# A change to a kernel

A Trainium2 kernel in raw Bass. Each change is traced through the code before it is run; then its result is given, and at the end why.

## The inputs

From the reference program:

~~~python
kernel_name = 'mk_seq_preln_d1_jaxref_r4_8678d0'
_drawn_inputs = setup_inputs
def setup_inputs(seed: int=0):
    np.random.seed(seed)
    _w = jnp.asarray
    def _L0_attn_setup():
        import math
        import jax, jax.numpy as jnp
        import numpy as np
        N_HEADS = 8
        EPS = 1e-05
        key = jax.random.key(seed)
        ks = jax.random.split(key, 5)
        B, L, D = (4, 512, 256)
        w_scale = 0.02
        return {'x': jax.random.normal(ks[0], (B, L, D), dtype=jnp.float32), 'Wq': jax.random.normal(ks[1], (D, D), dtype=jnp.float32) * w_scale, 'Wk': jax.random.normal(ks[2], (D, D), dtype=jnp.float32) * w_scale, 'Wv': jax.random.normal(ks[3], (D, D), dtype=jnp.float32) * w_scale, 'Wo': jax.random.normal(ks[4], (D, D), dtype=jnp.float32) * w_scale, 'gn_weight': jnp.ones((D,), dtype=jnp.float32), 'gn_bias': jnp.zeros((D,), dtype=jnp.float32)}
    _L0_attn_in = _L0_attn_setup()
    def _L0_ffn_setup():
        import jax, jax.numpy as jnp
        import numpy as np
        MAX_VAL = 100.0
        key = jax.random.key(seed)
        k1, k2, k3 = jax.random.split(key, 3)
        B, S, D_IN, D_OUT = (4, 2048, 256, 256)
        x = jax.random.normal(k1, (B, S, D_IN), dtype=jnp.float32)
        weights = jax.random.normal(k2, (D_OUT, D_IN), dtype=jnp.float32)
        scale = jnp.ones((D_OUT,), dtype=jnp.float32)
        bias = jax.random.normal(k3, (D_OUT,), dtype=jnp.float32)
        return {'x': x, 'weights': weights, 'scale': scale, 'bias': bias}
    _L0_ffn_in = _L0_ffn_setup()
    _d = {'L0_attn_x': _L0_attn_in['x'], 'L0_attn_Wq': _L0_attn_in['Wq'], 'L0_attn_Wk': _L0_attn_in['Wk'], 'L0_attn_Wv': _L0_attn_in['Wv'], 'L0_attn_Wo': _L0_attn_in['Wo'], 'L0_attn_gn_weight': _L0_attn_in['gn_weight'], 'L0_attn_gn_bias': _L0_attn_in['gn_bias'], 'L0_ffn_weights': _L0_ffn_in['weights'], 'L0_ffn_scale': _L0_ffn_in['scale'], 'L0_ffn_bias': _L0_ffn_in['bias']}
    _x0 = _d['L0_attn_x']
    _d['L0_attn_x'] = jax.random.normal(jax.random.fold_in(jax.random.key(seed), 1), (8, 512, 256), dtype=_x0.dtype)
    del _x0
    return _d
def setup_inputs(seed=0):
    import zlib
    import numpy as np
    out = dict(_drawn_inputs(seed))
    spreads = {'L0_attn_gn_weight': (1.0, 0.2),
     'L0_attn_gn_bias': (0.0, 0.298),
     'L0_ffn_scale': (1.0, 0.2)}
    factors = {}
    for name, (base, spread) in spreads.items():
        noise = np.random.default_rng([zlib.crc32(name.encode()), seed]).standard_normal(out[name].shape)
        drawn = base * np.exp(spread * noise) if base else spread * noise
        out[name] = jnp.asarray(drawn.astype(out[name].dtype))
    for name, factor in factors.items():
        out[name] = (out[name] * factor).astype(out[name].dtype)
    return out
~~~

## The kernel

This version passes the check below.

~~~python
from contextlib import ExitStack
import numpy as np
import concourse.bass as bass
from concourse import mybir
F32 = mybir.dt.float32
F16 = mybir.dt.float16
ALU = mybir.AluOpType
ACT = mybir.ActivationFunctionType
P = 128
B = 8
L = 512
D = 256
H = 8
DH = D // H
KC = D // P
HG = P // DH
NT = L // P
EPS = 1e-5
MAX_VAL = 100.0
class Seq:
    def __init__(self, offset, turn=None):
        self.offset, self.turn = offset, turn
        self.parity = offset % 2
    def __add__(self, k):
        return Seq(self.offset + k, self.turn)
    def count(self, each, more=0):
        fixed = self.offset * each + more
        return fixed if self.turn is None else self.turn * (2 * each) + fixed
    def same_parity_count(self, each, more=0):
        fixed = self.offset // 2 * each + more
        return fixed if self.turn is None else self.turn * each + fixed
    def is_(self, n):
        return self.turn is None and self.offset == n
def build(nc, x, wq_n, wk_n, wv_n, wo_t, ffn_t, columns, decay_q, decay_k, squares, out):
    x_v = x.rearrange("b (j p) c -> b p j c", p=P)
    out_v = out.rearrange("b (j p) c -> b p j c", p=P)
    halves = lambda w: w.rearrange("(k p) n -> p k n", p=P)
    with ExitStack() as ctx:
        def sb(name, shape, dt=F32):
            return ctx.enter_context(nc.sbuf_tensor(name, shape, dt))
        def sem(name):
            return ctx.enter_context(nc.semaphore(name))
        wn = [sb(f"wn{m}", [P, KC, D]) for m in range(3)]
        rowmax = sb("rowmax", [P, 3, KC])
        rowinv = sb("rowinv", [P, 3, KC])
        unscale = sb("unscale", [P, 3, KC])
        unscale_v2 = sb("unscale_v2", [P, KC])
        wscaled = [sb(f"wscaled{m}", [P, KC, D]) for m in range(3)]
        w16 = [sb(f"w16_{m}", [P, 2, KC, D], F16) for m in range(3)]
        w16T = [sb(f"w16T_{m}", [P, 2, KC, D], F16) for m in range(3)]
        ident16 = sb("ident16", [P, P], F16)
        wo = sb("wo", [P, KC, D])
        woscaled = sb("woscaled", [P, KC, D])
        wo16 = sb("wo16", [P, 2, KC, D], F16)
        reach = sb("reach", [P, 4])
        reach_all = sb("reach_all", [P, 2])
        reach_inv = sb("reach_inv", [P, 2])
        gn_abs = sb("gn_abs", [P, 2, KC])
        gn_cols = sb("gn_cols", [P, 2, KC])
        out_scale = sb("out_scale", [P, 1])
        wf = sb("wf", [P, KC, D])
        wpos = sb("wpos", [P, KC, D])
        wsign = sb("wsign", [P, KC, D], F16)
        cols = sb("cols", [P, 4, KC])
        dq = sb("dq", [P, KC, L])
        dk = sb("dk", [P, KC, L])
        sq = sb("sq", [P, 4, P])
        ident, causal, same_head, head_avg = (sq[:, n, :] for n in range(4))
        neg_half = sb("neg_half", [P, NT])
        dve_gate, pool_gate = sb("dve_gate", [P, 1]), sb("pool_gate", [P, 1])
        xs = [sb(f"xs{p}", [P, NT, D]) for p in range(2)]
        st1 = sb("st1", [P, NT, 6])
        mv1 = sb("mv1", [P, NT, 2])
        nm1 = sb("nm1", [P, NT])
        ve1 = sb("ve1", [P, NT])
        rs1 = sb("rs1", [P, NT])
        xn = sb("xn", [P, NT, D])
        xh = sb("xh", [P, KC, L], F16)
        xl = sb("xl", [P, KC, L], F16)
        qT = sb("qT", [P, KC, L])
        kT = sb("kT", [P, KC, L])
        ktok = sb("ktok", [P, NT, D])
        v = sb("v", [P, NT, D])
        probs = [sb(f"probs{p}", [P, HG, P]) for p in range(2)]
        state = [sb(f"state{p}", [P, KC, P]) for p in range(2)]
        gst = sb("gst", [P, KC, 6])
        gmv = sb("gmv", [P, KC, 2])
        gm = sb("gm", [P, KC])
        gv = sb("gv", [P, KC])
        gmean = sb("gmean", [P, KC])
        ga = sb("ga", [P, KC])
        gdev = sb("gdev", [P, KC])
        gdev2 = sb("gdev2", [P, KC])
        gz = sb("gz", [P, KC])
        gve = sb("gve", [P, KC])
        grs = sb("grs", [P, KC])
        gscale = sb("gscale", [P, KC])
        gms = sb("gms", [P, KC])
        gbias = sb("gbias", [P, KC])
        yn = sb("yn", [P, KC, L])
        yh = sb("yh", [P, KC, L], F16)
        yl = sb("yl", [P, KC, L], F16)
        x1 = [sb(f"x1_{p}", [P, NT, D]) for p in range(2)]
        st2 = sb("st2", [P, NT, 6])
        mv2 = sb("mv2", [P, NT, 2])
        nm2 = sb("nm2", [P, NT])
        ve2 = sb("ve2", [P, NT])
        rs2 = sb("rs2", [P, NT])
        nb2 = sb("nb2", [P, NT])
        xn2 = sb("xn2", [P, NT, D])
        hi = sb("hi", [P, KC, L], F16)
        lo = sb("lo", [P, KC, L], F16)
        fT = sb("fT", [P, KC, L])
        clipped = sb("clipped", [P, NT, D])
        res = [sb(f"res{p}", [P, NT, D]) for p in range(2)]
        ps = ctx.enter_context(nc.psum_tensor("ps", [P, 8, 512], F32))
        Y, STATE, MISC = 4, 6, 7
        w_in, squares_in = sem("w_in"), sem("squares_in")
        x_in = [sem(f"x_in{p}") for p in range(2)]
        stored = [sem(f"stored{p}") for p in range(2)]
        weight_in = [sem(f"weight_in{m}") for m in range(3)]
        set_up, w16_ok, wT_ps, wT_sb = sem("set_up"), sem("w16_ok"), sem("wT_ps"), sem("wT_sb")
        reach_ok, reach_max, wo_ok = sem("reach_ok"), sem("reach_max"), sem("wo_ok")
        xnT_ps, q_ps, k_ps, v_ps = sem("xnT_ps"), sem("q_ps"), sem("k_ps"), sem("v_ps")
        gn_ps, wo_ps, ktok_ps = sem("gn_ps"), sem("wo_ps"), sem("ktok_ps")
        scores_ps = sem("scores_ps")
        state_ps = sem("state_ps")
        y_ps = sem("y_ps")
        xn2T_ps, ffn_ps, back_ps = sem("xn2T_ps"), sem("ffn_ps"), sem("back_ps")
        aggr1, ln1_st = sem("aggr1"), sem("ln1_st")
        q_sb, k_sb = sem("q_sb"), sem("k_sb")
        gn_st = sem("gn_st")
        x1_sb = sem("x1_sb")
        aggr2, ln2_st = sem("aggr2"), sem("ln2_st")
        masked = sem("masked")
        state_sb = sem("state_sb")
        xl_sb, yh_sb, yl_sb = sem("xl_sb"), sem("yh_sb"), sem("yl_sb")
        lo_sb, clip_sb = sem("lo_sb"), sem("clip_sb")
        xh_sb, v_sb, yn_sb, ktok_sb = sem("xh_sb"), sem("v_sb"), sem("yn_sb"), sem("ktok_sb")
        hi_sb, fT_sb = sem("hi_sb"), sem("fT_sb")
        const_ok, x_copied = sem("const_ok"), sem("x_copied")
        rs1_ok, xn_ok, grs_ok, rs2_ok, nb2_ok, xn2_ok, res_ok = (
            sem(n) for n in ("rs1_ok", "xn_ok", "grs_ok", "rs2_ok", "nb2_ok", "xn2_ok", "res_ok"))
        xn2b_ok = sem("xn2b_ok")
        UNITS = NT * KC
        GN_STEPS = 16
        UNIT = 1024.0
        FITS = 2.0 ** 14
        FREE = 1
        N_W = 5 * 16
        def steps(eng, step):
            step(Seq(0), True)
            with eng.Fori(0, (B - 2) // 2) as r:
                odd = Seq(1, r)
                step(odd, True)
                step(odd + 1, True)
            step(Seq(B - 1), True, last=True)
            step(Seq(B), False, last=True)
        block = ctx.enter_context(nc.Block())
        @block.sync
        def _(sp):
            def load_x(s):
                if not s.is_(1):
                    sp.wait_ge(xn_ok, (s + -1).count(1))
                    sp.wait_ge(x_copied, (s + -1).count(1))
                sp.dma_start(xs[s.parity][:, :, :], x_v[s.count(1)]).then_inc(x_in[s.parity], 16)
            sp.dma_start(xs[0][:, :, :], x_v[0]).then_inc(x_in[0], 16)
            rows = lambda w: w.rearrange("(g p) n -> p g n", p=P)
            sp.dma_start(wn[0][:, :, :], rows(wq_n)).then_inc(weight_in[0], 16)
            sp.dma_start(sq[:, :, :], squares.rearrange("n p m -> p n m")).then_inc(squares_in, 16)
            sp.dma_start(wn[1][:, :, :], rows(wk_n)).then_inc(weight_in[1], 16)
            sp.dma_start(wn[2][:, :, :], rows(wv_n)).then_inc(weight_in[2], 16)
            for sbuf, dram in ((dq, halves(decay_q)), (dk, halves(decay_k)), (cols, columns),
                               (wo, halves(wo_t)), (wf, halves(ffn_t))):
                sp.dma_start(sbuf[:, :, :], dram).then_inc(w_in, 16)
            sp.dma_start(xs[1][:, :, :], x_v[1]).then_inc(x_in[1], 16)
            def step(cur, has_cur, last=False):
                if cur.is_(0):
                    return
                if not last:
                    load_x(cur + 1)
                prev = cur + -1
                sp.wait_ge(res_ok, prev.count(1, 1 + FREE))
                sp.dma_start(out_v[prev.count(1)], res[prev.parity][:, :, :]).then_inc(stored[prev.parity], 16)
            steps(sp, step)
            for p in range(2):
                sp.wait_ge(stored[p], 16 * (B // 2) + FREE)
        @block.tensor
        def _(pe):
            def xn_transposes(s, kc):
                if kc == 0:
                    pe.wait_ge(xn_ok, s.count(1, 1))
                else:
                    pe.wait_ge(xl_sb, s.count(2, 1))
                for j in range(NT):
                    mm = pe.transpose(ps[:, STATE, j * P:(j + 1) * P], xn[:, j, kc * P:(kc + 1) * P], ident)
                mm.then_inc(xnT_ps, 1)
            PARTS = ((0, 0), (0, 1), (1, 0))
            def project_qk(s, m, bank, done, g):
                for kc in range(KC):
                    if m == 0 and g == 0:
                        pe.wait_ge(xl_sb, s.count(2, kc + 1))
                    for n, (pw, px) in enumerate(PARTS):
                        mm = pe.matmul(ps[:, bank + g, :], w16T[m][:, pw, kc, g * P:(g + 1) * P],
                                       (xh, xl)[px][:, kc, :], start=(kc == 0 and n == 0),
                                       stop=(kc == KC - 1 and n == len(PARTS) - 1))
                mm.then_inc(done, 1)
            def project_v(s, half):
                bank = (MISC, STATE)[half]
                for j in range(2):
                    t, n = 2 * half + j, 0
                    for px, pw in PARTS:
                        for kc in range(KC):
                            mm = pe.matmul(ps[:, bank, j * D:(j + 1) * D], (xh, xl)[px][:, kc, t * P:(t + 1) * P],
                                           w16T[2][:, pw, kc, :], start=(n == 0), stop=(n == 3 * KC - 1))
                            n += 1
                mm.then_inc(v_ps, 1)
            def out_projection(s, half):
                for j in range(2):
                    t, n = 2 * half + j, 0
                    for py, pw in PARTS:
                        for kc in range(KC):
                            mm = pe.matmul(ps[:, Y + half, j * D:(j + 1) * D], (yh, yl)[py][:, kc, t * P:(t + 1) * P],
                                           wo16[:, pw, kc, :], start=(n == 0), stop=(n == 3 * KC - 1))
                            n += 1
                mm.then_inc(wo_ps, 1)
            def k_transposes(s, half):
                for j in range(2):
                    c = 2 * half + j
                    for g in range(KC):
                        mm = pe.transpose(ps[:, 2 + half, j * D + g * P:j * D + (g + 1) * P],
                                          kT[:, g, c * P:(c + 1) * P], ident)
                mm.then_inc(ktok_ps, 1)
            def scores(s, u):
                c, g = divmod(u, KC)
                for h in range(HG):
                    rows = slice(h * DH, (h + 1) * DH)
                    mm = pe.matmul(ps[:, h, 0:P], kT[rows, g, c * P:(c + 1) * P], qT[rows, g, c * P:(c + 1) * P],
                                   start=True, stop=True)
                mm.then_inc(scores_ps, 1)
            def update_state(s, c):
                if c == 0:
                    pe.wait_ge(v_sb, s.count(2, 2))
                    pe.wait_ge(ktok_sb, s.count(2, 1))
                else:
                    pe.wait_ge(state_sb, s.count(3, c))
                for g in range(KC):
                    mm = pe.matmul(ps[:, STATE, g * P:(g + 1) * P], ktok[:, c, g * P:(g + 1) * P],
                                   v[:, c, g * P:(g + 1) * P], start=(c == 0 and g == 0), stop=(c == NT - 2),
                                   skip_group_check=True)
                mm.then_inc(state_ps, 1)
            def outputs(s, u):
                c, g = divmod(u, KC)
                ys = ps[:, Y + g, c * P:(c + 1) * P]
                if c:
                    if g == 0:
                        pe.wait_ge(state_sb, s.count(3, c))
                    pe.matmul(ys, state[(c - 1) % 2][:, g, :], qT[:, g, c * P:(c + 1) * P],
                              start=True, stop=False, skip_group_check=True)
                for h in range(HG):
                    mm = pe.matmul(ps[h * DH:(h + 1) * DH, Y + g, c * P:(c + 1) * P],
                                   v[:, c, g * P + h * DH:g * P + (h + 1) * DH], probs[u % 2][:, h, :],
                                   start=(c == 0), stop=True, skip_group_check=True)
                if c == NT - 1:
                    mm.then_inc(y_ps, 1)
            def xn2_transposes(s, kc):
                if kc == 0:
                    pe.wait_ge(xn2_ok, s.count(1, 1 + FREE))
                    pe.wait_ge(xn2b_ok, s.count(1, 1))
                for j in range(NT):
                    mm = pe.transpose(ps[:, MISC, j * P:(j + 1) * P], xn2[:, j, kc * P:(kc + 1) * P], ident)
                mm.then_inc(xn2T_ps, 1)
            def ffn(s, o):
                n = 0
                for part in (hi, lo):
                    for kc in range(KC):
                        mm = pe.matmul(ps[:, MISC, :], wsign[:, kc, o * P:(o + 1) * P], part[:, kc, :],
                                       start=(n == 0), stop=(n == 2 * KC - 1))
                        n += 1
                mm.then_inc(ffn_ps, 1)
            def back_transposes(s, half):
                for j in range(2):
                    t = 2 * half + j
                    for o in range(KC):
                        mm = pe.transpose(ps[:, MISC, j * D + o * P:j * D + (o + 1) * P],
                                          fT[:, o, t * P:(t + 1) * P], ident)
                mm.then_inc(back_ps, 1)
            def second_half(s, n):
                if n == 0:
                    xn2_transposes(s, 0)
                elif n == 1:
                    pe.wait_ge(lo_sb, s.count(2, 1))
                    xn2_transposes(s, 1)
                elif n == 2:
                    pe.wait_ge(lo_sb, s.count(2, 2))
                    ffn(s, 0)
                elif n == 3:
                    pe.wait_ge(fT_sb, s.count(2, 1))
                    ffn(s, 1)
                elif n == 4:
                    pe.wait_ge(fT_sb, s.count(2, 2))
                    back_transposes(s, 0)
                elif n == 5:
                    pe.wait_ge(clip_sb, s.count(2, 1 + FREE))
                    back_transposes(s, 1)
            def step(cur, has_cur, last=False):
                has_prev = not cur.is_(0)
                prev = cur + -1
                if has_cur:
                    project_qk(cur, 0, 0, q_ps, 1)
                if has_prev:
                    pe.wait_ge(gn_st, prev.count(GN_STEPS, 6))
                    pe.matmul(ps[:, STATE, 0:KC], head_avg, gm[:, :], start=True, stop=True).then_inc(gn_ps, 1)
                if has_cur:
                    project_qk(cur, 1, 2, k_ps, 0)
                if has_prev:
                    pe.wait_ge(gn_st, prev.count(GN_STEPS, 10))
                    pe.matmul(ps[:, STATE, 0:KC], head_avg, gz[:, :], start=True, stop=True).then_inc(gn_ps, 1)
                if has_cur:
                    project_qk(cur, 1, 2, k_ps, 1)
                    if has_prev and not cur.is_(1):
                        pe.wait_ge(clip_sb, prev.count(2, FREE))
                    project_v(cur, 0)
                    if has_prev:
                        pe.wait_ge(gn_st, prev.count(GN_STEPS, 11))
                    project_v(cur, 1)
                    pe.wait_ge(k_sb, cur.count(2, 2))
                    for half in range(2):
                        k_transposes(cur, half)
                if has_prev:
                    if cur.is_(1):
                        pe.wait_ge(wo_ok, 1)
                    pe.wait_ge(yl_sb, prev.count(2, 2))
                    out_projection(prev, 0)
                if has_cur:
                    pe.wait_ge(q_sb, cur.count(2, 2))
                    pe.wait_ge(ktok_sb, cur.count(2, 2))
                    scores(cur, 0)
                if has_prev:
                    out_projection(prev, 1)
                if not has_cur:
                    pe.wait_ge(clip_sb, prev.count(2, FREE))
                    for n in range(6):
                        second_half(prev, n)
                    return
                update_state(cur, 0)
                for u in range(UNITS):
                    c, g = divmod(u, KC)
                    pe.wait_ge(masked, cur.count(UNITS, u + 1))
                    if u + 1 < UNITS:
                        scores(cur, u + 1)
                    if has_prev and c == 0:
                        pe.wait_ge(x1_sb, prev.count(2, 1 + g))
                    outputs(cur, u)
                    if g == 0 and 0 < c < NT - 1:
                        update_state(cur, c)
                    if u == 7 and not last:
                        project_qk(cur + 1, 0, 0, q_ps, 0)
                    if u >= 2 and has_prev:
                        second_half(prev, u - 2)
                    if u in (5, 6) and not last:
                        if u == 5:
                            pe.wait_ge(state_sb, cur.count(3, 3))
                        xn_transposes(cur + 1, u - 5)
            pe.wait_ge(squares_in, 16)
            for m in range(3):
                pe.wait_ge(w16_ok, m + 1)
                bank = ps[:, m, :].bitcast(F16).rearrange("p (h k d) -> p h k d", h=2, k=KC)
                for part in range(2):
                    for kc in range(KC):
                        for g in range(KC):
                            mm = pe.transpose(bank[:, part, kc, g * P:(g + 1) * P],
                                              w16[m][:, part, g, kc * P:(kc + 1) * P], ident16[:, :])
                mm.then_inc(wT_ps, 1)
                if m == 0:
                    for kc in range(KC):
                        xn_transposes(Seq(0), kc)
            pe.wait_ge(wT_sb, 3)
            project_qk(Seq(0), 0, 0, q_ps, 0)
            steps(pe, step)
        @block.vector
        def _(dve):
            def ln_tile(j, src, st, aggr):
                dve.bn_stats(st[:, j, :], src[:, j, :]).then_inc(aggr, 1)
            def ln_sums(s, st, mv, nm, ve, aggr, done):
                dve.wait_ge(aggr, s.count(2 * NT, NT))
                dve.memset(dve_gate[:, :], 0.0)
                for j in range(NT):
                    dve.bn_aggr(mv[:, j, :], st[:, j, :]).then_inc(aggr, 1)
                dve.wait_ge(aggr, s.count(2 * NT, 2 * NT))
                dve.tensor_scalar(ve[:, :], mv[:, :, 1], EPS, None, ALU.add).then_inc(done, 1)
                dve.tensor_scalar(nm[:, :], mv[:, :, 0], -1.0, None, ALU.mult).then_inc(done, 1)
            def ln1_tiles(s, tiles):
                if 0 in tiles:
                    dve.wait_ge(x_in[s.parity], s.same_parity_count(16, 16))
                    if not s.is_(0):
                        dve.wait_ge(xn_ok, s.count(1))
                for j in tiles:
                    ln_tile(j, xs[s.parity], st1, aggr1)
            def ln1_sums(s):
                ln_sums(s, st1, mv1, nm1, ve1, aggr1, ln1_st)
            def ln2_tile(s, j):
                dve.wait_ge(x1_sb, s.count(2, 1 + j // 2))
                if j == 0 and not s.is_(0):
                    dve.wait_ge(xn2_ok, s.count(1, FREE))
                    dve.wait_ge(xn2T_ps, s.count(2, FREE))
                ln_tile(j, x1[s.parity], st2, aggr2)
            def ln2_sums(s):
                ln_sums(s, st2, mv2, nm2, ve2, aggr2, ln2_st)
            def decayed(s, g, bank, seen, table, dst, done):
                dve.wait_ge(seen, s.count(2, g + 1))
                dve.tensor_tensor(dst[:, g, :], ps[:, bank + g, :], table[:, g, :], ALU.mult).then_inc(done, 1)
            def gn_row(s, g):
                dve.wait_ge(y_ps, s.count(2, g + 1))
                dve.bn_stats(gst[:, g, :], ps[:, Y + g, :]).then_inc(gn_st, 1)
            def gn_rows(s):
                dve.wait_ge(gn_st, s.count(GN_STEPS, 2))
                dve.memset(dve_gate[:, :], 0.0)
                for g in range(KC):
                    dve.bn_aggr(gmv[:, g, :], gst[:, g, :]).then_inc(gn_st, 1)
                dve.wait_ge(gn_st, s.count(GN_STEPS, 4))
                dve.tensor_tensor(gm[:, :], gmv[:, :, 0], unscale[:, 2, :], ALU.mult).then_inc(gn_st, 1)
                dve.tensor_tensor(gv[:, :], gmv[:, :, 1], unscale_v2[:, :], ALU.mult).then_inc(gn_st, 1)
            def gn_deviation(s):
                dve.wait_ge(gn_ps, s.count(2, 1))
                dve.tensor_tensor(gdev[:, :], ps[:, STATE, 0:KC], gm[:, :], ALU.subtract).then_inc(gn_st, 1)
                dve.tensor_copy(gmean[:, :], ps[:, STATE, 0:KC]).then_inc(gn_st, 1)
                dve.wait_ge(gn_st, s.count(GN_STEPS, 8))
                dve.tensor_tensor(gdev2[:, :], gdev[:, :], gdev[:, :], ALU.mult).then_inc(gn_st, 1)
                dve.wait_ge(gn_st, s.count(GN_STEPS, 9))
                dve.tensor_tensor(gz[:, :], gdev2[:, :], gv[:, :], ALU.add).then_inc(gn_st, 1)
            def gn_variance(s):
                dve.wait_ge(gn_ps, s.count(2, 2))
                dve.tensor_scalar(gve[:, :], ps[:, STATE, 0:KC], EPS, None, ALU.add).then_inc(gn_st, 1)
            def gn_affine(s):
                dve.wait_ge(grs_ok, s.count(1, 1))
                dve.tensor_tensor(ga[:, :], grs[:, :], gn_cols[:, 0, :], ALU.mult).then_inc(gn_st, 1)
                dve.wait_ge(gn_st, s.count(GN_STEPS, 12))
                dve.tensor_tensor(gscale[:, :], ga[:, :], unscale[:, 2, :], ALU.mult).then_inc(gn_st, 1)
                dve.tensor_tensor(gms[:, :], gmean[:, :], ga[:, :], ALU.mult).then_inc(gn_st, 1)
                dve.wait_ge(gn_st, s.count(GN_STEPS, 14))
                dve.tensor_tensor(gbias[:, :], gn_cols[:, 1, :], gms[:, :], ALU.subtract).then_inc(gn_st, 2)
            def split_yn(s, g):
                dve.wait_ge(yn_sb, s.count(2, g + 1))
                dve.tensor_copy(yh[:, g, :], yn[:, g, :]).then_inc(yh_sb, 1)
                dve.wait_ge(yh_sb, s.count(2, g + 1))
                dve.tensor_tensor(yl[:, g, :], yn[:, g, :], yh[:, g, :], ALU.subtract).then_inc(yl_sb, 1)
            def residual(s, half):
                dve.wait_ge(wo_ps, s.count(2, half + 1))
                if half == 0:
                    dve.wait_ge(x_copied, s.count(1, 1))
                j = slice(2 * half, 2 * half + 2)
                dve.scalar_tensor_tensor(x1[s.parity][:, j, :], ps[:, Y + half, :].rearrange("p (j c) -> p j c", j=2),
                                         out_scale[:, :], x1[s.parity][:, j, :], ALU.mult, ALU.add).then_inc(x1_sb, 1)
            def mask(s, u):
                dve.wait_ge(scores_ps, s.count(UNITS, u + 1))
                dve.tensor_tensor(probs[u % 2][:, :, :], ps[:, 0:HG, 0:P],
                                  causal.rearrange("p (a t) -> p a t", a=1).broadcast_to([P, HG, P]),
                                  ALU.mult).then_inc(masked, 1)
            def copy_state(s, c):
                dve.wait_ge(state_ps, s.count(3, c + 1))
                dve.tensor_tensor(state[c % 2][:, :, :], ps[:, STATE, 0:KC * P].rearrange("p (g n) -> p g n", g=KC),
                                  same_head.rearrange("p (a t) -> p a t", a=1).broadcast_to([P, KC, P]),
                                  ALU.mult).then_inc(state_sb, 1)
            def xn_low(s, kc):
                dve.wait_ge(xh_sb, s.count(2, kc + 1))
                dve.tensor_tensor(xl[:, kc, :], ps[:, STATE, :], xh[:, kc, :], ALU.subtract).then_inc(xl_sb, 1)
            def low_part(s, kc):
                dve.wait_ge(hi_sb, s.count(2, kc + 1))
                dve.tensor_tensor(lo[:, kc, :], ps[:, MISC, :], hi[:, kc, :], ALU.subtract).then_inc(lo_sb, 1)
            def clip(s, half):
                dve.wait_ge(back_ps, s.count(2, half + 1))
                if half == 0 and not (s.is_(0)):
                    dve.wait_ge(res_ok, s.count(1, FREE))
                dve.tensor_scalar(clipped[:, 2 * half:2 * half + 2, :],
                                  ps[:, MISC, :].rearrange("p (j c) -> p j c", j=2),
                                  MAX_VAL, -MAX_VAL, ALU.min, ALU.max).then_inc(clip_sb, 1)
            def step(cur, has_cur, last=False):
                has_prev = not (cur.is_(0))
                prev = cur + -1
                if has_prev:
                    gn_rows(prev)
                    gn_deviation(prev)
                if has_cur:
                    decayed(cur, 0, 0, q_ps, dq, qT, q_sb)
                if has_prev:
                    gn_variance(prev)
                if has_cur:
                    decayed(cur, 1, 0, q_ps, dq, qT, q_sb)
                    decayed(cur, 0, 2, k_ps, dk, kT, k_sb)
                if has_prev:
                    gn_affine(prev)
                if has_cur:
                    decayed(cur, 1, 2, k_ps, dk, kT, k_sb)
                if has_prev:
                    split_yn(prev, 0)
                    split_yn(prev, 1)
                    residual(prev, 0)
                    ln2_tile(prev, 0)
                if not has_cur:
                    ln2_tile(prev, 1)
                    residual(prev, 1)
                    ln2_tile(prev, 2)
                    ln2_tile(prev, 3)
                    ln2_sums(prev)
                    low_part(prev, 0)
                    low_part(prev, 1)
                    clip(prev, 0)
                    clip(prev, 1)
                    return
                for u in range(UNITS):
                    mask(cur, u)
                    if u in (1, 3, 5):
                        copy_state(cur, u // 2)
                    if has_prev:
                        if u == 0:
                            residual(prev, 1)
                            ln2_tile(prev, 1)
                        if u == 1:
                            ln2_tile(prev, 2)
                            ln2_tile(prev, 3)
                            ln2_sums(prev)
                        if u in (3, 4):
                            low_part(prev, u - 3)
                        if u == 7:
                            clip(prev, 0)
                    if not last:
                        if u in (2, 3):
                            ln1_tiles(cur + 1, (2 * u - 4, 2 * u - 3))
                            if u == 3:
                                ln1_sums(cur + 1)
                        if u in (6, 7):
                            xn_low(cur + 1, u - 6)
                    if u == 7:
                        gn_row(cur, 0)
                        gn_row(cur, 1)
                        if has_prev:
                            clip(prev, 1)
            ln1_tiles(Seq(0), range(NT))
            ln1_sums(Seq(0))
            chain = [0]
            def after(ins):
                chain[0] += 1
                ins.then_inc(set_up, 1)
                dve.wait_ge(set_up, chain[0])
            dve.wait_ge(squares_in, 16)
            after(dve.tensor_copy(ident16[:, :], ident))
            for m in range(3):
                dve.wait_ge(weight_in[m], 16)
                after(dve.tensor_reduce(rowmax[:, m, :], wn[m][:, :, :], mybir.AxisListType.X, ALU.max,
                                        apply_absolute_value=True))
                after(dve.tensor_scalar(unscale[:, m, :], rowmax[:, m, :], 1e-30, 1.0 / UNIT, ALU.max, ALU.mult))
                after(dve.reciprocal(rowinv[:, m, :], unscale[:, m, :]))
                for g in range(KC):
                    ins = dve.tensor_scalar(wscaled[m][:, g, :], wn[m][:, g, :], rowinv[:, m, g:g + 1], None,
                                            ALU.mult)
                after(ins)
                after(dve.tensor_copy(w16[m][:, 0, :, :], wscaled[m][:, :, :]))
                dve.tensor_tensor(w16[m][:, 1, :, :], wscaled[m][:, :, :], w16[m][:, 0, :, :],
                                  ALU.subtract).then_inc(w16_ok, 1)
                if m == 0:
                    xn_low(Seq(0), 0)
                    xn_low(Seq(0), 1)
            dve.wait_ge(w_in, N_W)
            after(dve.tensor_tensor(unscale_v2[:, :], unscale[:, 2, :], unscale[:, 2, :], ALU.mult))
            for table, m in ((dq, 0), (dk, 1)):
                for g in range(KC):
                    ins = dve.tensor_scalar(table[:, g, :], table[:, g, :], unscale[:, m, g:g + 1], None, ALU.mult)
            after(ins)
            after(dve.tensor_reduce(reach[:, 0:1], wo[:, :, :], mybir.AxisListType.XY, ALU.max,
                                    apply_absolute_value=True))
            after(dve.tensor_scalar(gn_abs[:, :, :], cols[:, 0:2, :], -1.0, None, ALU.mult))
            after(dve.tensor_tensor(gn_abs[:, :, :], gn_abs[:, :, :], cols[:, 0:2, :], ALU.max))
            after(dve.scalar_tensor_tensor(reach[:, 2:4], gn_abs[:, 0, :], float(L * DH) ** 0.5, gn_abs[:, 1, :],
                                           ALU.mult, ALU.add))
            dve.tensor_reduce(reach[:, 1:2], reach[:, 2:4], mybir.AxisListType.X, ALU.max).then_inc(reach_ok, 1)
            dve.wait_ge(reach_max, 1)
            after(dve.tensor_scalar(reach_all[:, :], reach_all[:, :], 1e-30, None, ALU.max))
            after(dve.reciprocal(reach_inv[:, :], reach_all[:, :]))
            after(dve.tensor_scalar(out_scale[:, :], reach_all[:, 0:1], reach_all[:, 1:2], 1.0 / (UNIT * FITS),
                                    ALU.mult, ALU.mult))
            after(dve.tensor_scalar(woscaled[:, :, :], wo[:, :, :], reach_inv[:, 0:1], UNIT, ALU.mult, ALU.mult))
            after(dve.tensor_scalar(gn_cols[:, :, :], cols[:, 0:2, :], reach_inv[:, 1:2], FITS, ALU.mult, ALU.mult))
            after(dve.tensor_copy(wo16[:, 0, :, :], woscaled[:, :, :]))
            after(dve.tensor_tensor(wo16[:, 1, :, :], woscaled[:, :, :], wo16[:, 0, :, :], ALU.subtract))
            after(dve.tensor_scalar(wpos[:, :, :], wf[:, :, :], 0.0, 2.0, ALU.is_ge, ALU.mult))
            dve.tensor_scalar(wsign[:, :, :], wpos[:, :, :], -1.0, None, ALU.add).then_inc(wo_ok, 1)
            steps(dve, step)
        @block.scalar
        def _(act):
            def copy_xh(s, kc):
                act.wait_ge(xnT_ps, s.count(2, kc + 1))
                act.copy(xh[:, kc, :], ps[:, STATE, :]).then_inc(xh_sb, 1)
            def step(cur, has_cur, last=False):
                has_prev = not (cur.is_(0))
                prev = cur + -1
                if has_prev:
                    act.wait_ge(gn_st, prev.count(GN_STEPS, GN_STEPS))
                    for g in range(KC):
                        act.activation(yn[:, g, :], ps[:, Y + g, :], ACT.Identity, bias=gbias[:, g:g + 1],
                                       scale=gscale[:, g:g + 1]).then_inc(yn_sb, 1)
                if has_cur:
                    act.wait_ge(x_in[cur.parity], cur.same_parity_count(16, 16))
                    if has_prev:
                        act.wait_ge(res_ok, prev.count(1, FREE))
                    act.copy(x1[cur.parity][:, :, :], xs[cur.parity][:, :, :]).then_inc(x_copied, 1)
                if has_cur:
                    for half in range(2):
                        act.wait_ge(v_ps, cur.count(2, half + 1))
                        act.copy(v[:, 2 * half:2 * half + 2, :],
                                 ps[:, (MISC, STATE)[half], :].rearrange("p (j c) -> p j c", j=2)).then_inc(v_sb, 1)
                    for half in range(2):
                        act.wait_ge(ktok_ps, cur.count(2, half + 1))
                        act.copy(ktok[:, 2 * half:2 * half + 2, :],
                                 ps[:, 2 + half, :].rearrange("p (j c) -> p j c", j=2)).then_inc(ktok_sb, 1)
                if has_prev:
                    act.wait_ge(nb2_ok, prev.count(1, 1))
                    if not prev.is_(0):
                        act.wait_ge(xn2T_ps, prev.count(2, FREE))
                    for j in range(NT // 2, NT):
                        ins = act.activation(xn2[:, j, :], x1[prev.parity][:, j, :], ACT.Identity,
                                             bias=nb2[:, j:j + 1], scale=rs2[:, j:j + 1])
                    ins.then_inc(xn2b_ok, 1)
                    for kc in range(KC):
                        act.wait_ge(xn2T_ps, prev.count(2, kc + 1 + FREE))
                        act.copy(hi[:, kc, :], ps[:, MISC, :]).then_inc(hi_sb, 1)
                for o in range(KC):
                    if has_prev:
                        act.wait_ge(ffn_ps, prev.count(2, o + 1))
                        act.activation(fT[:, o, :], ps[:, MISC, :], ACT.Identity, bias=cols[:, 3, o:o + 1],
                                       scale=cols[:, 2, o:o + 1]).then_inc(fT_sb, 1)
                    if not last:
                        copy_xh(cur + 1, o)
            for m in range(3):
                act.wait_ge(wT_ps, m + 1)
                act.copy(w16T[m][:, :, :, :].rearrange("p h k d -> p (h k d)"),
                         ps[:, m, :].bitcast(F16)).then_inc(wT_sb, 1)
                if m == 0:
                    for kc in range(KC):
                        copy_xh(Seq(0), kc)
            act.wait_ge(w_in, N_W)
            steps(act, step)
        @block.gpsimd
        def _(pool):
            pool.memset(neg_half[:, :], -0.5).then_inc(const_ok, 1)
            for done in (res_ok, xn2_ok, xn2T_ps, clip_sb, *stored):
                pool.sem_inc(done, FREE)
            pool.wait_ge(const_ok, 1)
            def norm1(s):
                pool.wait_ge(ln1_st, s.count(2, 2))
                pool.tensor_tensor(rs1[:, :], ve1[:, :], neg_half[:, :], ALU.pow).then_inc(rs1_ok, 1)
                pool.wait_ge(rs1_ok, s.count(1, 1))
                if not s.is_(0):
                    pool.wait_ge(xnT_ps, s.count(2))
                pool.tensor_tensor(pool_gate[:, :], neg_half[:, 0:1], neg_half[:, 0:1], ALU.add)
                for j in range(NT):
                    ins = pool.tensor_scalar(xn[:, j, :], xs[s.parity][:, j, :], nm1[:, j:j + 1], rs1[:, j:j + 1],
                                             ALU.add, ALU.mult)
                ins.then_inc(xn_ok, 1)
            def norm2(s):
                pool.wait_ge(ln2_st, s.count(2, 2))
                pool.tensor_tensor(rs2[:, :], ve2[:, :], neg_half[:, :], ALU.pow).then_inc(rs2_ok, 1)
                pool.wait_ge(rs2_ok, s.count(1, 1))
                if not s.is_(0):
                    pool.wait_ge(xn2T_ps, s.count(2, FREE))
                pool.tensor_tensor(nb2[:, :], nm2[:, :], rs2[:, :], ALU.mult).then_inc(nb2_ok, 1)
                for j in range(NT // 2):
                    ins = pool.tensor_scalar(xn2[:, j, :], x1[s.parity][:, j, :], nm2[:, j:j + 1], rs2[:, j:j + 1],
                                             ALU.add, ALU.mult)
                ins.then_inc(xn2_ok, 1)
            def step(cur, has_cur, last=False):
                has_prev = not (cur.is_(0))
                prev = cur + -1
                if has_prev:
                    pool.wait_ge(gn_st, prev.count(GN_STEPS, 11))
                    pool.tensor_tensor(grs[:, :], gve[:, :], neg_half[:, 0:KC], ALU.pow).then_inc(grs_ok, 1)
                if has_prev:
                    norm2(prev)
                if not last:
                    norm1(cur + 1)
                if has_prev:
                    pool.wait_ge(clip_sb, prev.count(2, 2 + FREE))
                    if not prev.is_(0):
                        pool.wait_ge(stored[prev.parity], prev.same_parity_count(16, FREE))
                    pool.tensor_tensor(res[prev.parity][:, :, :], clipped[:, :, :], x1[prev.parity][:, :, :],
                                       ALU.add).then_inc(res_ok, 1)
            norm1(Seq(0))
            pool.wait_ge(reach_ok, 1)
            pool.partition_all_reduce(reach_all[:, :], reach[:, 0:2], P, bass.bass_isa.ReduceOp.max).then_inc(reach_max, 1)
            steps(pool, step)
def constants():
    start, stop = np.log(1.0 / 32.0), np.log(1.0 / 512.0)
    ramp = np.linspace(start, stop, H).astype(np.float32)
    gamma = (np.float32(1.0) - np.exp(ramp)).astype(np.float64)
    power = np.arange(L) - L // 2
    by_head = gamma[:, None] ** power[None, :]
    decay_q = np.repeat(by_head, DH, axis=0).astype(np.float32)
    decay_k = np.repeat(1.0 / by_head, DH, axis=0).astype(np.float32)
    n = np.arange(P)
    same = (n[:, None] // DH) == (n[None, :] // DH)
    squares = np.stack([np.eye(P), n[:, None] <= n[None, :], same, same / DH]).astype(np.float32)
    return decay_q, decay_k, squares
def by_partition(vectors):
    return np.stack(vectors).reshape(len(vectors), KC, P).transpose(2, 0, 1)
def kernel(**inputs):
    import numpy as _np
    import concourse.bacc as _bacc
    from concourse import mybir as _mybir
    from concourse.bass_utils import run_bass_kernel_spmd as _run
    nc = _bacc.Bacc("TRN2", target_bir_lowering=False, num_devices=1)
    a = {k: _np.asarray(v) for k, v in inputs.items()}
    decay_q, decay_k, squares = constants()
    given = {
        "x": a["L0_attn_x"],
        "wq": a["L0_attn_Wq"], "wk": a["L0_attn_Wk"], "wv": a["L0_attn_Wv"],
        "wo_t": a["L0_attn_Wo"].T, "ffn_t": a["L0_ffn_weights"].T,
        "columns": by_partition([a["L0_attn_gn_weight"], a["L0_attn_gn_bias"], a["L0_ffn_scale"], a["L0_ffn_bias"]]),
        "decay_q": decay_q, "decay_k": decay_k, "squares": squares,
    }
    given = {k: _np.ascontiguousarray(v) for k, v in given.items()}
    aps = [nc.dram_tensor(k, v.shape, _mybir.dt.from_np(v.dtype), kind="ExternalInput").ap() for k, v in given.items()]
    res = nc.dram_tensor("res_out", given["x"].shape, _mybir.dt.from_np(given["x"].dtype), kind="ExternalOutput").ap()
    build(nc, *aps, res)
    r = _run(nc, [given], core_ids=[0])
    return r.results[0]["res_out"]
~~~

## The check

Each version is built for the chip and then run in the instruction-level simulator with its race detector on. The run must end, and the outputs must be finite and agree with the reference within bounds. A version can fail by a data race, a semaphore race, a deadlock, NaN or inf, wrong values, a read of memory that it has not written, or a refusal by the build. The simulator fills memory that was never written with NaN and refuses most reads of bytes that still belong to an earlier tile.

## Change 1, to the kernel above

~~~diff
--- before.py
+++ after.py
@@ -234,10 +234,13 @@
             def scores(s, u):
                 c, g = divmod(u, KC)
                 for h in range(HG):
+                    if u and h % 2 == 0:
+                        pe.wait_ge(masked, s.count(2 * UNITS, 2 * u - 1 + h // 2))
                     rows = slice(h * DH, (h + 1) * DH)
                     mm = pe.matmul(ps[:, h, 0:P], kT[rows, g, c * P:(c + 1) * P], qT[rows, g, c * P:(c + 1) * P],
                                    start=True, stop=True)
-                mm.then_inc(scores_ps, 1)
+                    if h % 2:
+                        mm.then_inc(scores_ps, 1)
             def update_state(s, c):
                 if c == 0:
                     pe.wait_ge(v_sb, s.count(2, 2))
@@ -346,9 +349,9 @@
                 update_state(cur, 0)
                 for u in range(UNITS):
                     c, g = divmod(u, KC)
-                    pe.wait_ge(masked, cur.count(UNITS, u + 1))
                     if u + 1 < UNITS:
                         scores(cur, u + 1)
+                    pe.wait_ge(masked, cur.count(2 * UNITS, 2 * u + 2))
                     if has_prev and c == 0:
                         pe.wait_ge(x1_sb, prev.count(2, 1 + g))
                     outputs(cur, u)
@@ -453,10 +456,11 @@
                 dve.scalar_tensor_tensor(x1[s.parity][:, j, :], ps[:, Y + half, :].rearrange("p (j c) -> p j c", j=2),
                                          out_scale[:, :], x1[s.parity][:, j, :], ALU.mult, ALU.add).then_inc(x1_sb, 1)
             def mask(s, u):
-                dve.wait_ge(scores_ps, s.count(UNITS, u + 1))
-                dve.tensor_tensor(probs[u % 2][:, :, :], ps[:, 0:HG, 0:P],
-                                  causal.rearrange("p (a t) -> p a t", a=1).broadcast_to([P, HG, P]),
-                                  ALU.mult).then_inc(masked, 1)
+                for pair in range(2):
+                    dve.wait_ge(scores_ps, s.count(2 * UNITS, 2 * u + pair + 1))
+                    dve.tensor_tensor(probs[u % 2][:, 2 * pair:2 * pair + 2, :], ps[:, 2 * pair:2 * pair + 2, 0:P],
+                                      causal.rearrange("p (a t) -> p a t", a=1).broadcast_to([P, 2, P]),
+                                      ALU.mult).then_inc(masked, 1)
             def copy_state(s, c):
                 dve.wait_ge(state_ps, s.count(3, c + 1))
                 dve.tensor_tensor(state[c % 2][:, :, :], ps[:, STATE, 0:KC * P].rearrange("p (g n) -> p g n", g=KC),
~~~

### Trace

1. The diff, hunk by hunk.
 - `scores`: for `u > 0`, a wait on `masked` before `h = 0` and before `h = 2`. `scores_ps` is now incremented after `h = 1` and `h = 3`. Touches PSUM banks 0..3 and semaphores `masked` and `scores_ps`.
 - PE unit loop: the wait for `masked` moves from before `scores(cur, u + 1)` to after it, with count `2 * u + 2` on a base of `2 * UNITS`.
 - `mask`: one DVE multiply over four banks becomes two multiplies over two banks each. Each has a `scores_ps` wait and a `masked` increment, and writes half of `probs[u % 2]`.

2. Counts per sequence. UNITS is 8. `scores` runs for u = 0..7 and increments at h = 1 and 3, giving 16. `mask` runs for u = 0..7 with two pairs, giving 16. The base is `2 * UNITS` = 16 at all three kinds of wait. For `Seq(0)` the base is 0. For `Seq(1, r)`, `count` gives `r * 32 + 16`, which is 16·(1+2r). For `odd + 1` it gives `r * 32 + 32`. `Seq(7)` gives 112, and the final value is 128. `gn_st` also ends at 8·16 = 128, so the size is not new. No other line waits on `masked` or `scores_ps`, so no stale base of 8 remains.

3. The wait inside `scores`. The count is `2 * u - 1 + h // 2`. For u = 1: h = 0 waits 1 and h = 2 waits 2. For u = 4: 7 and 8. For u = 7: 13 and 14. Mask of unit u-1 posts 2(u-1)+1 = 2u-1 after pair 0 (banks 0 and 1) and 2u after pair 1 (banks 2 and 3). Hence h = 0 and h = 1 overwrite banks 0 and 1 only after their reader completed, and h = 2 and h = 3 overwrite banks 2 and 3 only after theirs.

4. Could PE writes to banks 0 and 1 collide with the DVE pair 1 read of the previous unit? That read is `ps[:, 2:4, 0:P]`, banks 2 and 3. The Trainium skill (PSUM) puts a collision at bank × quadrant, and different banks run clean. In the other direction, while PE fills banks 2 and 3 for unit u+1, DVE may read banks 0 and 1 of unit u+1, again disjoint. The overlap introduced by the change stays across banks.

5. Does the increment on h = 1 cover h = 0? The matmuls use different row groups (`rows` starts at 0, 32, 64, 96) and may run together, but the Trainium skill (TensorE) states that matmuls complete in program order. The increment sits on the h = 1 matmul itself, so it signals completion of h = 0 and h = 1. Likewise h = 3 covers everything. Each row tile still has its own bank, so two row tiles never write one bank at once. Every matmul there has `start=True` in its own bank, so no accumulation group is disturbed by the split.

6. Unit 0 has no `masked` wait. Who last used banks 0..3? In `step`, `q_sb` at 2 shows both reads of banks 0 and 1 done, and `ktok_sb` at 2 shows the ScalarE reads of banks 2 and 3 done. Both waits stand before `scores(cur, 0)` unchanged. The preceding sequence's mask 7 is covered by the PE wait at u = 7, count 16, which precedes `outputs(cur, 7)` and `project_qk(cur + 1, 0, 0, q_ps, 0)`, the next writer of bank 0. `project_qk` into banks 1, 2 and 3 comes later still on the same queue.

7. Reads of `probs` by `outputs`. Iteration 0 waits 2, iteration 3 waits 8, iteration 7 waits 16: both pairs of unit u are written. The moved wait still stands before `outputs`, so all four head slices `probs[u % 2][:, h, :]` are ready.

8. Overwriting `probs`: mask(u) pair 0 now starts after only half of scores(u). Must outputs(u-2) be done? PE order is iteration u-2: scores(u-1), outputs(u-2); iteration u-1: scores(u). The h = 1 matmul of scores(u) lies after all of outputs(u-2), so program-order completion makes `scores_ps` at 2u+1 imply those reads. Example u = 2: value 5 follows outputs(0), the last reader of `probs[0]`. Across sequences, unit 0 overwrites `probs[0]` after scores(cur, 0), which is issued after outputs(6) and outputs(7) of the preceding one; unit 1 follows likewise. Closed for the earlier increment too.

9. Deadlock check. PE before the loop posts `scores_ps` 1 and 2 without any `masked` wait. DVE masks both pairs, posting 1 and 2, which are exactly what scores(1) needs. `copy_state` c = 0 follows mask(1) and needs `state_ps` 1, posted before the loop. c = 1 follows mask(3) and needs 2, posted by `update_state` after outputs(2), which PE reaches with `masked` at 8 not needed: scores(3) needs 6 and outputs(2) needs 6. outputs(2) needs `state_sb` 1, from DVE after mask(1). c = 2 follows mask(5), and `update_state(cur, 2)` comes after outputs(4), which needs only 10. With a previous sequence, `residual(prev, 1)` follows mask(0) and needs `wo_ps` 2, issued after scores(cur, 0) without another demand on DVE beyond earlier work. No cycle appears.

10. Did another access depend on the moved wait? Between its old and new places only `scores(cur, u + 1)` is issued. It reads `kT` and `qT`, covered by `q_sb`, and by `k_sb` before the transposes. Its h = 2 wait demands the same DVE completion as the old wait, and the later wait is the same value again for u < 7. `qT` and `kT` are overwritten by `decayed` after next-sequence `q_ps` and `k_ps`, whose PE instructions follow every scores matmul.

11. Operands of the new multiply: output `[P, 2, P]` SBUF fp32, input `ps[:, 2 * pair:2 * pair + 2, 0:P]` as `[P, 2, 128]`, mask broadcast to `[P, 2, P]`. One PSUM input, one SBUF input, all from partition 0. Pairs cover head slices 0..1 and 2..3, with the same product as before. No buffer grows.

12. Weighing. Counts agree on every trip, each semaphore has one incrementing engine working in order, and no bank is shared at one time. The riskiest new access is the early DVE write of `probs[u % 2]` pair 0 while scores(u) is half issued; it is closed by `mm.then_inc(scores_ps, 1)` on h = 1, behind outputs(u-2) in PE order. The forecast is that the version passes.

Verdict before the run: it passes the check (chance of passing: 95 in 100).

### Result

The version passed the check.

## Why change 1 passed

A near version failed with a data race:

~~~text
PsumBankConflict: PSUM bank conflict (core 0): DVE READ(ps) and the earlier PE WRITE(ps) both use PSUM bank 0, partitions 0-31, and nothing orders them: the earlier instruction is PE instruction #93 and engine DVE is only synchronized with PE instructions through #92.
Prior Instruction I-216 :  PE Matmult out=[dt.float32@ps_set+128:[[4096, 128], [1, 128]]] in=[dt.float32@qT_set+512:[[1024, 32], [1, 128]], dt.float32@kT_set+512:[[1024, 32], [1, 128]]] start_tensor_calc=True stop_tensor_calc=True tile_size=(32, 128) tile_position=(0, 0) 
[cut]
~~~

From that version to this one (the hunks that bear on the fault; one other is left out):

~~~diff
--- before.py
+++ after.py
@@ -235,8 +235,11 @@
                 c, g = divmod(u, KC)
                 for h in range(HG):
+                    if u and h % 2 == 0:
+                        pe.wait_ge(masked, s.count(2 * UNITS, 2 * u - 1 + h // 2))
                     rows = slice(h * DH, (h + 1) * DH)
-                    mm = pe.matmul(ps[:, h, u % 2 * P:(u % 2 + 1) * P], kT[rows, g, c * P:(c + 1) * P], qT[rows, g, c * P:(c + 1) * P],
+                    mm = pe.matmul(ps[:, h, 0:P], kT[rows, g, c * P:(c + 1) * P], qT[rows, g, c * P:(c + 1) * P],
                                    start=True, stop=True)
-                mm.then_inc(scores_ps, 1)
+                    if h % 2:
+                        mm.then_inc(scores_ps, 1)
             def update_state(s, c):
                 if c == 0:
@@ -339,6 +342,4 @@
                 if has_prev:
                     out_projection(prev, 1)
-                if has_cur:
-                    scores(cur, 1)
                 if not has_cur:
                     pe.wait_ge(clip_sb, prev.count(2, FREE))
@@ -349,7 +350,7 @@
                 for u in range(UNITS):
                     c, g = divmod(u, KC)
-                    pe.wait_ge(masked, cur.count(UNITS, u + 1))
-                    if u > 0 and u + 1 < UNITS:
+                    if u + 1 < UNITS:
                         scores(cur, u + 1)
+                    pe.wait_ge(masked, cur.count(2 * UNITS, 2 * u + 2))
                     if has_prev and c == 0:
                         pe.wait_ge(x1_sb, prev.count(2, 1 + g))
~~~

The easiest break is PSUM bank sharing: PE writes unit u+1 scores while DVE still masks unit u. `pe.wait_ge(masked, s.count(2 * UNITS, 2 * u - 1 + h // 2))` prevents it. Inside `scores(s, u)`, the wait before h = 0 needs 2u-1, so the mask of banks 0 and 1 is done. The wait before h = 2 needs 2u, so banks 2 and 3 are free. While DVE reads banks 2 and 3 of one unit, PE may write only banks 0 and 1 among the four score banks, and the reverse holds after `if h % 2:` posts the first pair.

The near version called `scores(cur, 1)` before the loop, with no `masked` wait, into columns 128 to 255 of the same banks. The message names that matmul: output `ps_set+128`, operands at `+512` (g = 1, c = 0), 32 rows at tile position (0, 0), so unit 1, h = 0. The DVE read is likely `mask(cur, 0)`, ordered only through PE instruction #92, while the write is #93. Disjoint columns did not help. The rule, in the message and in the Trainium skill (PSUM), is that conflicts go by bank and 32-partition quadrant, not by address. This version removes that early call and splits the overlap by bank pairs.

The trace in hindsight. The forecast was right. Steps 3 and 4 decided it: the waits 2u-1 and 2u free banks 0 and 1, then 2 and 3, before each overwrite. Recounted, u = 4 waits for 7 and 8, u = 7 for 13 and 14, and a sequence posts 16 on each semaphore. Step 8 also holds: `scores_ps` at 5 follows `outputs(cur, 0)`, the last reader of `probs[0]` before unit 2. The pass settles the deadlock question of step 9 and the race questions for the simulator. That matmuls complete in issue order rests on the Trainium skill (TensorE), as step 5 states. The chip itself was not run.

To carry over. When PE scores for the next unit are made to overlap the DVE mask of the current one, list the PSUM banks each side touches at every semaphore value: separate columns of one bank in the same quadrant still conflict, while separate banks with a wait per bank pair do not.
